# A change to a kernel

A Trainium2 kernel in raw Bass. Each change is traced through the code before it is run; then its result is given, and at the end why.

## The inputs

From the reference program:

~~~python
kernel_name = 'mk_macaron_d1_jaxref_r8_79d78f'
~~~

The reference program's inputs, by name, type and shape:

~~~text
L0_attn_x: float32 [8, 512, 128]
L0_attn_w1_w: float32 [128, 128]
L0_attn_w1_b: float32 [128]
L0_attn_v1_w: float32 [128, 128]
L0_attn_v1_b: float32 [128]
L0_attn_w2_w: float32 [128, 128]
L0_attn_w2_b: float32 [128]
L0_attn_conv_w: float32 [128, 1, 3]
L0_attn_A: float32 [64, 64]
L0_attn_Bm: float32 [64, 128]
L0_attn_Cm: float32 [128, 64]
L0_attn_ln1_g: float32 [128]
L0_attn_ln1_b: float32 [128]
L0_attn_ln2_g: float32 [128]
L0_attn_ln2_b: float32 [128]
L0_attn_ff1_w: float32 [256, 128]
L0_attn_ff1_b: float32 [256]
L0_attn_ff2_w: float32 [128, 256]
L0_attn_ff2_b: float32 [128]
L0_ffn_gate_w: float32 [128, 8]
L0_ffn_gate_b: float32 [8]
L0_ffn_w1: float32 [8, 128, 512]
L0_ffn_b1: float32 [8, 512]
L0_ffn_w2: float32 [8, 512, 128]
L0_ffn_b2: float32 [8, 128]
L0_ffn_ws1: float32 [128, 512]
L0_ffn_bs1: float32 [512]
L0_ffn_ws2: float32 [512, 128]
L0_ffn_bs2: float32 [128]
~~~

## The kernel

This version passes the check below. Parts that the changes do not touch are left out, as marked.

~~~python
from contextlib import ExitStack
import numpy as np
import concourse.bass as bass
from concourse import mybir
F32 = mybir.dt.float32
I32 = mybir.dt.int32
ALU = mybir.AluOpType
ACT = mybir.ActivationFunctionType
AX = mybir.AxisListType
P = 128
TW = 512
SUB = TW // P
EPS = 1e-5
NEG = -3.0e38
CH = 16
RSQRT_SEED = float(0x5F3759DF)
NEWTON = 3
HALF_T = 4
HALF_S = HALF_T * SUB
PAIRS, SINGLES = 16, 7
UNITS = PAIRS + SINGLES
ROWS = PAIRS * 2 * P + SINGLES * P
SHB = HALF_S // 2
W1, V1, W2, F1, F2, BM, CM = 0, 1, 2, 3, 5, 7, 8
class Unit:
    def __init__(self, m, kind, f, h, q, r):
        self.m, self.kind, self.f, self.h, self.q, self.r = m, kind, f, h, q, r
        self.routed = kind == "R"
        self.w = P if self.routed and q >= PAIRS else 2 * P
        self.nb = self.w // P
        self.row = q * 2 * P if q < PAIRS else PAIRS * 2 * P + (q - PAIRS) * P
def main_order():
    parts = [("S", 0, 0, 0, 8), ("S", 0, 1, 0, 4), ("R", 0, 0, 0, UNITS), ("R", 0, 1, 0, UNITS), ("S", 0, 1, 4, 8),
             ("S", 1, 0, 0, 8), ("R", 1, 0, 0, UNITS), ("S", 1, 1, 0, 2), ("R", 1, 1, 0, UNITS), ("S", 1, 1, 2, 8)]
    units, r = [], 0
    for kind, f, h, lo, hi in parts:
        for q in range(lo, hi):
            units.append(Unit(len(units), kind, f, h, q, r if kind == "R" else None))
            r += kind == "R"
    return units
# ... lines 41 to 54 left out
SWEEPS = sweeps()
NSQ = 9
UNIT = main_order()
ROUTED = [u for u in UNIT if u.routed]
PAUSE_AT, PAUSE = 62, 20
GROUP = 4
PACE = {("sc", 0, 0): range(0, 8), ("sc", 0, 1): range(12, 20), ("ga", 0, 0): range(36, 44), ("ga", 0, 1): range(58, 62),
        ("sc", 1, 0): range(62, 69), ("sc", 1, 1): range(87, 94), ("ga", 1, 0): range(96, 104), ("ga", 1, 1): range(120, 124)}
def aux_order():
    aux = {}
    def put(slot, name, *key):
        aux.setdefault(slot, []).append((name,) + key)
    def prepare(f, h, at):
        for t in range(HALF_T):
            put(at + t, "ST", 3 * f, 4 * h + t)
        put(at + 4, "CH", 3 * f, h)
        for t in range(HALF_T):
            put(at + 5 + t, "NM", f, 4 * h + t)
            put(at + 6 + t, "PT", f, 4 * h + t)
            put(at + 7 + t, "PTC", f, 4 * h + t)
        put(at + 11, "GT", f, h)
        put(at + 12, "R1", f, h)
        put(at + 12, "TW", f, h)
        put(at + 13, "CN", f, h)
        put(at + 14, "R2", f, h)
    def mix(h, at):
        for t in range(HALF_T):
            k, s = 4 * h + t, at[t]
            put(s, "CB", 0, k)
            put(s + 1, "ST", 1, k)
            put(s + 1, "CH", 1, k)
            put(s + 2, "NR", k)
            put(s + 4, "T", k)
            put(s + 4, "HT", k)
            put(s + 6, "WV", k)
            put(s + 6, "X1", k)
            put(s + 7, "VZ", k)
            put(s + 7, "CV", k)
            put(s + 8, "TH", k)
            put(s + 8, "VV", k)
            put(s + 9, "XC", k)
            put(s + 11, "BM", k)
            put(s + 11, "UE", k)
    def scan(h, at):
        for n in range(len(SWEEPS)):
            put(at + n, "SW", h, n)
            put(at + n, "SD", h, n)
    def gate(h, at):
        for t in range(HALF_T):
            k, s = 4 * h + t, at + t
            put(s, "CMM", k)
            put(s + 1, "GM", k)
            put(s + 2, "OW", k)
            put(s + 3, "RD", k)
            put(s + 4, "ST", 2, k)
        put(at + 8, "CH", 2, h)
    def feed(h, at):
        for t in range(HALF_T):
            k, s = 4 * h + t, at + t
            put(s, "NR2", k)
            put(s + 1, "T2", k)
            put(s + 2, "HT2", k)
            put(s + 2, "XR", k)
            put(s + 3, "FF1", k)
            put(s + 4, "GE", k)
            put(s + 5, "FF2", k)
            put(s + 6, "XD", k)
# ... lines 122 to 125 left out
    put(32, "WT", 2)
    for l in range(1, NSQ):
        put(32 + 2 * l, "PW", l)
    mix(0, [76, 82, 88, 94])
    scan(0, 107)
    gate(0, 120)
    feed(0, 129)
    prepare(1, 0, 136)
    mix(1, [128, 134, 140, 146])
    scan(1, 159)
    gate(1, 172)
    feed(1, 181)
    prepare(1, 1, 188)
    for t, s in enumerate([238, 243, 248, 253]):
        put(s, "CB", 1, t)
        put(s + 2, "OUT", t)
    return aux
def plan():
    aux = aux_order()
    tick = {2 * u.m + (PAUSE if u.m >= PAUSE_AT else 0): u for u in UNIT}
    steps = []
    for s in range(min(min(aux), 0), max(max(aux), max(tick)) + 4):
        if s in tick:
            u = tick[s]
            after = [("X", u.m + 1)] if u.m + 1 < len(UNIT) and UNIT[u.m + 1].routed else []
            entry = bool(after) and not u.routed
            steps += [("UP", u.m)] + after if entry else after + [("UP", u.m)]
        steps += aux.get(s, [])
        if s - 3 in tick:
            steps.append(("DN", tick[s - 3].m))
    for k in range(HALF_T, 2 * HALF_T):
        steps += [("CB", 1, k), ("OUT", k)]
    return steps
PLAN = plan()
MOMENTS = {step[1:]: n + 1 for n, step in enumerate(p for p in PLAN if p[0] == "CH")}
FILLS = {"PT": 1, "GT": 1, "CN": 1, "WT": 1, "PW": 1, "T": 1, "WV": 2, "BM": 1, "SW": 1, "CMM": 1, "OW": 1, "T2": 1,
         "FF1": 2, "FF2": 1}
FILL = {}
for step in PLAN:
    for part in range(FILLS.get(step[0], 0)):
        FILL[step + (part,)] = (len(FILL) % 4, len(FILL) // 4)
def macaron_kernel(nc, x, w1_w, w1_b, v1_w, v1_b, w2_w, w2_b, conv_w, A, Bm, Cm, ln1_g, ln1_b, ln2_g, ln2_b,
                   ff1_w, ff1_b, ff2_w, ff2_b, gate_w, gate_b, ew1, eb1, ew2, eb2, sw1, sb1, sw2, sb2, out):
    NB, TS, D = x.shape
    E, _, HID = ew1.shape
    HC = HID // P
    NS = NB * SUB
    NE = E + 1
    NST = A.shape[0]
# ... lines 175 to 177 left out
    cols, n_rows, row_loads = {}, 0, []
# ... lines 179 to 184 left out
        cols[name] = n_rows
        row_loads.append((n_rows, n, ap))
        n_rows += n
    xs_dram = [nc.dram_tensor(f"sorted_x{h}_dram", (ROWS, D), F32).ap() for h in range(2)]
    ys_dram = [nc.dram_tensor(f"sorted_y{h}_dram", (ROWS, D), F32).ap() for h in range(2)]
    with ExitStack() as ctx:
        def sb(name, shape, dt=F32):
            return ctx.enter_context(nc.sbuf_tensor(name, shape, dt))
        def sem(name):
            return ctx.enter_context(nc.semaphore(name))
        x_tok = sb("x_tok", [P, NS, D])
        W = sb("W", [P, NE, 2, HID])
        b2bc = sb("b2bc", [P, NE, D])
        XN = sb("XN", [P, NS, D])
        xfT = sb("xfT", [P, NS * P])
        G = sb("G", [P, 3, 2, SUB, D])
        w1r = sb("w1r", [P, 3, HID])
        hf = sb("hf", [P, 2, HC, 2 * P])
        xin = sb("xin", [P, 3, 2, D])
        xb = sb("xb", [P, 2, 2 * P])
        yo = sb("yo", [P, 3, 2, D])
        nrm2 = sb("nrm2", [P, 2, SUB, D])
        hT = sb("hT", [P, 2, TW])
# ... lines 208 to 218 left out
        ident = sb("ident", [P, P])
        before = sb("before", [P, P])
        ones = sb("ones", [P, P])
        rows = sb("rows", [P, P])
        colv = sb("colv", [P, n_rows + 1])
# ... lines 224 to 229 left out
        first = sb("first", [P, E * HALF_S])
# ... lines 231 to 252 left out
        posI = sb("posI", [P, 2, NS], I32)
        stage = G[:, :, :, :, :].rearrange("p a k s d -> p (a k s) d")
        zrow = gel[:, :, :, :].rearrange("p a c t -> p (a c t)")[:, 0:13 * D]
        HA, HB, Y, TX = (ctx.enter_context(nc.psum_tensor(n, [P, TW], F32)) for n in ("HA", "HB", "Y", "TX"))
        Z = [ctx.enter_context(nc.psum_tensor(f"Z{b}", [P, TW], F32)) for b in range(4)]
        def col(name, k=0):
            return colv[:, cols[name] + k:cols[name] + k + 1]
        s_x = [sem(f"x_tile{k}_loaded") for k in range(NB)]
# ... lines 261 to 269 left out
        s_mom = sem("moments_ready")
        s_pb = sem("x_biased")
        s_colv = sem("bias_columns_ready")
        s_rowT = sem("bias_rows_transposed")
        s_wTc = sem("weight_tiles_copied")
        s_tx = sem("x_transposed")
        s_in = [sem(f"xin{b}_loaded") for b in range(3)]
        s_xb = sem("xb_ready")
        s_w1 = [sem(f"w1r{b}_loaded") for b in range(3)]
        s_up = sem("up_banks_filled")
        s_gelu = sem("up_banks_emptied")
        s_y = sem("y_filled")
        s_ev = sem("y_emptied")
        s_yo = [sem(f"yo{b}_stored") for b in range(3)]
        s_sc = [sem(f"half{h}_scattered") for h in range(2)]
        s_ga = [sem(f"tile{t}_gathered") for t in range(HALF_T)]
        s_zfull = [sem(f"aux_bank{b}_filled") for b in range(4)]
        s_zfree = [sem(f"aux_bank{b}_emptied") for b in range(4)]
        s_chain = sem("vector_chain")
        s_nm = sem("half_normalised")
        s_ms = sem("choices_marked")
# ... lines 291 to 303 left out
        s_out = sem("out_stored")
        def filled(eng, *key):
            b, n = FILL[key]
            eng.wait_ge(s_zfull[b], n + 1)
        def emptied(eng, *key):
            b, n = FILL[key]
            eng.wait_ge(s_zfree[b], n + 1)
        def bank(*key):
            return Z[FILL[key][0]]
        def full(*key):
            return s_zfull[FILL[key][0]]
        def free(*key):
            return s_zfree[FILL[key][0]]
        def reserve(eng, *key):
            b, n = FILL[key]
            if n:
                eng.wait_ge(s_zfree[b], n)
        def since(eng, s, v):
            if v > 0:
                eng.wait_ge(s, v)
        def last_up(f, h):
            return 2 * max(u.m for u in UNIT if (u.kind, u.f, u.h) == ("S", f, h)) + 2
        def last_shared(f, h):
            return max(u.m for u in UNIT if (u.kind, u.f, u.h) == ("S", f, h)) + 1
        def first_routed(u):
            return u.routed and u.q == 0
        early = [(gw[:], gate_w), (gb[:], gate_b.rearrange("(a e) -> a e", a=1).to_broadcast([P, E]))]
# ... lines 331 to 343 left out
        def _(sp):
            def load_x(k):
                sp.dma_start(x_tok[:, SUB * k:SUB * (k + 1), :], x_view[:, SUB * k:SUB * (k + 1), :]
                             ).then_inc(s_x[k], 16)
            def load_w(n, s):
                a, b = (sw1, sw2) if n == 0 else (ew1[n - 1], ew2[n - 1])
                sp.dma_start(W[:, n, 0], a).then_inc(s, 16)
                sp.dma_start(W[:, n, 1].rearrange("p (c d) -> p c d", d=D), b.rearrange("(c p) d -> p c d", p=P)
                             ).then_inc(s, 16)
            def zero(h):
                sp.wait_ge(s_cst, 1)
                sp.dma_start(xs_dram[h].rearrange("(p a n) d -> p a (n d)", p=P, a=3),
                             zrow.unsqueeze(1).to_broadcast([P, 3, 13 * D])).then_inc(s_zf[h], 16)
# ... lines 357 to 362 left out
            for dst, src in b2_loads:
                sp.dma_start(dst, src).then_inc(s_b2, 16)
            for n in range(1, NE):
                load_w(n, s_wex)
            zero(1)
            sp.wait_ge(s_cst, 3)
            for dst, src in late:
                sp.dma_start(dst, src).then_inc(s_ld2, 16)
            def rows_in(u):
                if u.q == 0:
                    sp.wait_ge(s_sc[u.h], 16 * 2 * HALF_S * (u.f + 1))
                since(sp, s_tx, u.r - 2)
                sp.dma_start(xin[:, u.r % 3, 0:u.nb],
                             xs_dram[u.h][u.row:u.row + u.w, :].rearrange("(s p) d -> p s d", p=P)
                             ).then_inc(s_in[u.r % 3], 16)
            def rows_out(u):
                if u.f and u.q == 0:
                    sp.wait_ge(s_cb, HALF_T * (u.h + 1))
                sp.wait_ge(s_ev, u.m + 1)
                sp.dma_start(ys_dram[u.h][u.row:u.row + u.w, :].rearrange("(s p) d -> p s d", p=P),
                             yo[:, u.r % 3, 0:u.nb]).then_inc(s_yo[u.r % 3], 16)
            def w1_in(u):
                if first_routed(u):
                    sp.wait_ge(s_eid, 2 * u.f + u.h + 1)
                if u.r == 0:
                    sp.wait_ge(s_wex, 16 * 2 * E)
                e = sp.value_load(eid[0:1, 2 * u.f + u.h, u.q:u.q + 1], min_val=0, max_val=E)
                if u.r >= 3:
                    sp.wait_ge(s_up, 2 * ROUTED[u.r - 3].m + 2)
                sp.dma_start(w1r[:, u.r % 3], W[:, e, 0]).then_inc(s_w1[u.r % 3], 16)
            given = taken = 0
            for name, *key in PLAN:
                if name == "UP":
                    m = key[0]
                    while taken < len(ROUTED) and ROUTED[taken].m <= m + 2:
                        w1_in(ROUTED[taken])
                        taken += 1
                    while given < len(ROUTED) and ROUTED[given].m <= m + 3:
                        rows_in(ROUTED[given])
                        given += 1
                elif name == "DN" and UNIT[key[0]].routed:
                    rows_out(UNIT[key[0]])
                elif name == "OUT":
                    k = key[0]
                    sp.wait_ge(s_cb, NB + k + 1)
                    sp.dma_start(out_view[:, SUB * k:SUB * (k + 1), :], x_tok[:, SUB * k:SUB * (k + 1), :]
                                 ).then_inc(s_out, 16)
            sp.wait_ge(s_out, 16 * NB)
        @block.gpsimd
        def _(pool):
            pool.memset(zrow, 0.0).then_inc(s_cst, 1)
            pool.memset(ident[:], 0.0).then_inc(s_cst, 1)
            pool.memset(pw[:, 0, :], 0.0).then_inc(s_cst, 1)
            pool.memset(ones[:], 1.0).then_inc(s_cst, 1)
            pool.memset(before[:], 1.0).then_inc(s_cst, 1)
            pool.memset(first[:], 1.0).then_inc(s_cst, 1)
            pool.memset(first2[:], 1.0).then_inc(s_cst, 1)
            pool.wait_ge(s_cst, 7)
            nc.gpsimd.affine_select(out=ident[:], in_=ident[:], compare_op=ALU.not_equal, fill=1.0, base=0,
                                    pattern=[[-1, P]], channel_multiplier=1).then_inc(s_id, 1)
            nc.gpsimd.affine_select(out=before[:], in_=before[:], compare_op=ALU.is_gt, fill=0.0, base=0,
                                    pattern=[[1, P]], channel_multiplier=-1).then_inc(s_id, 1)
            for e in range(E):
                pool.memset(rank[:, e:e + 1], float(E - e)).then_inc(s_cst, 1)
            pool.memset(first[:].rearrange("p (e s) -> p e s", e=E)[:, :, 0:1], 0.0).then_inc(s_cst, 1)
            pool.memset(first2[:].rearrange("p (a e) -> p a e", a=2)[:, :, 0:1], 0.0).then_inc(s_cst, 1)
            pool.iota(starts[:, 0:PAIRS], [[2 * P, PAIRS]], base=0, channel_multiplier=0,
                      allow_small_or_imprecise_dtypes=True).then_inc(s_cst, 1)
            pool.iota(starts[:, PAIRS:UNITS], [[P, SINGLES]], base=PAIRS * 2 * P, channel_multiplier=0,
                      allow_small_or_imprecise_dtypes=True).then_inc(s_cst, 1)
            pool.memset(x1p[:], 0.0).then_inc(s_cst, 1)
            pool.wait_ge(s_b2, 16 * len(b2_loads))
            nc.gpsimd.tensor_tensor(b2bc[:, 1:NE], b2bc[:, 1:NE], b2bc[:, 0:1].to_broadcast([P, E, D]),
                                    ALU.add).then_inc(s_b2s, 1)
            def pace(run, n):
                units = PACE[run]
                if n % GROUP == 0 and n // GROUP < len(units):
                    since(pool, s_up, 2 * units[n // GROUP] + 1)
            def rows_of(k, i):
                return bass.IndirectOffsetOnAxis(posI[:, k, i:i + 1], 0)
            def scatter(f, h):
                pool.wait_ge(s_zf[h], 16)
                if f:
                    last = max(u.r for u in ROUTED if (u.f, u.h) == (0, h))
                    for b in range(3):
                        pool.wait_ge(s_in[b], 16 * len([r for r in range(last + 1) if r % 3 == b]))
                pool.wait_ge(s_nm, NB * f + HALF_T * (h + 1))
                pool.wait_ge(s_pos, 2 * f + h + 1)
                for i in range(HALF_S * h, HALF_S * (h + 1)):
                    for k in range(2):
                        pace(("sc", f, h), 2 * (i - HALF_S * h) + k)
                        pool.indirect_dma_start(xs_dram[h][:, :], rows_of(k, i), XN[:, i, :], None
                                                ).then_inc(s_sc[h], 16)
            def gather(f, h):
                last = max(u.r for u in ROUTED if (u.f, u.h) == (f, h))
                for b in range(3):
                    pool.wait_ge(s_yo[b], 16 * len([r for r in range(last + 1) if r % 3 == b]))
                for t in range(HALF_T):
                    j = NB * f + HALF_T * h + t
                    if j == 0:
                        pool.wait_ge(s_wTc, 3)
                    since(pool, s_cb, j - 2)
                    for s in range(SUB):
# ... lines 466 to 469 left out
            def add_bias(h):
                for k in range(HALF_T * h, HALF_T * (h + 1)):
                    pool.wait_ge(s_nr, k + 1)
                    xs = x_tok[:, SUB * k:SUB * (k + 1), :]
                    nc.gpsimd.tensor_tensor(xs, xs, bf2[:].unsqueeze(1).to_broadcast([P, SUB, D]), ALU.add
                                            ).then_inc(s_pb, 1)
            scatter(0, 0)
            scatter(0, 1)
            gather(0, 0)
            pool.wait_ge(s_ld2, 16 * len(late))
            add_bias(0)
            gather(0, 1)
# ... lines 482 to 487 left out
        def _(act):
            for dst, src in early:
                act.dma_start(dst, src).then_inc(s_ld, 16)
            act.wait_ge(s_rowT, 1)
            nc.scalar.activation(colv[:, 0:n_rows], TX[:, 0:n_rows], ACT.Copy).then_inc(s_colv, 1)
            nc.scalar.activation(colv[:, n_rows:n_rows + 1], TX[:, cols["v1_b"]:cols["v1_b"] + 1], ACT.Copy,
                                 scale=0.5).then_inc(s_colv, 1)
            def copy_x(u):
                since(act, s_up, 2 * (u.m - 2) + 2 if u.r >= 2 else 0)
                act.wait_ge(s_tx, u.r + 1)
                nc.scalar.activation(xb[:, u.r % 2, 0:u.w], TX[:, 0:u.w], ACT.Copy).then_inc(s_xb, 1)
            def gelu(u):
                since(act, s_y, u.m - 1)
                if u.m == 0:
                    act.wait_ge(s_colv, 2)
                if first_routed(u):
                    act.wait_ge(s_eid, 2 * u.f + u.h + 1)
                e = act.value_load(eid[0:1, 2 * u.f + u.h, u.q:u.q + 1], min_val=0, max_val=E) if u.routed else None
                for c in range(HC):
                    if c % 2 == 0:
                        act.wait_ge(s_up, 2 * u.m + c // 2 + 1)
                    bias = colv[:, bass.ds(e * HC + (cols["b1"] + c), 1)] if u.routed else col("b1", c)
                    o = (c % 2) * 2 * P
                    ins = nc.scalar.activation(hf[:, u.m % 2, c, 0:u.w], (HA, HB)[c // 2][:, o:o + u.w], ACT.Gelu,
                                               bias=bias)
                    if c % 2:
                        ins.then_inc(s_gelu, 1)
            def normalise(dst, src, k, which, done):
                for s in range(SUB):
                    i = SUB * k + s
                    ins = nc.scalar.activation(dst(s), src[:, i, :], ACT.Identity, scale=rst[:, which, i:i + 1],
                                               bias=nmr[:, which, i:i + 1])
                ins.then_inc(done, 1)
            for name, *key in PLAN:
                if name == "X":
# ... lines 523 to 525 left out
                elif name == "PTC":
# ... lines 527 to 530 left out
                    nc.scalar.activation(xfT[:, k * TW:(k + 1) * TW], bank("PT", f, k, 0)[:], ACT.Copy
                                         ).then_inc(free("PT", f, k, 0), 1)
                elif name == "NM":
                    f, k = key
# ... lines 535 to 560 left out
                elif name == "WT":
# ... lines 562 to 572 left out
                    else:
                        nc.scalar.activation(wT[:, CM], src[:, 0:P], ACT.Copy)
                        nc.scalar.activation(pwT[:, 0], src[:, P:2 * P], ACT.Copy).then_inc(free("WT", b, 0), 1)
                    act.wait_ge(free("WT", b, 0), FILL["WT", b, 0][1] + 1)
                    act.sem_inc(s_wTc, 1)
                elif name == "PW":
# ... lines 579 to 581 left out
                    nc.scalar.activation(pwT[:, l], bank("PW", l, 0)[:, P:2 * P], ACT.Copy
                                         ).then_inc(free("PW", l, 0), 1)
                elif name == "HT":
                    k = key[0]
# ... lines 586 to 588 left out
                    nc.scalar.activation(hT[:, k % 2], bank("T", k, 0)[:], ACT.Identity, scale=col("ln1_g"),
                                         bias=col("ln1_b")).then_inc(free("T", k, 0), 1)
                elif name == "X1":
                    k = key[0]
# ... lines 593 to 596 left out
                    nc.scalar.activation(x1p[:, k % 2, 1:TW + 1], bank("WV", k, 0)[:], ACT.Identity, bias=col("w1_b")
                                         ).then_inc(free("WV", k, 0), 1)
                elif name == "VZ":
                    k = key[0]
                    filled(act, "WV", k, 1)
                    act.wait_ge(s_up, last_up(0, k // HALF_T))
                    since(act, s_vv, k - 1)
                    nc.scalar.activation(xfT[:, k * TW:(k + 1) * TW], bank("WV", k, 1)[:], ACT.Identity,
                                         bias=col("v1_b"))
                    nc.scalar.activation(thv[:, k % 2], bank("WV", k, 1)[:], ACT.Tanh, scale=0.5,
                                         bias=colv[:, n_rows:n_rows + 1]).then_inc(free("WV", k, 1), 1)
                elif name == "TH":
                    k = key[0]
                    act.wait_ge(s_cv, k + 1)
                    since(act, s_xc, k - 1)
                    nc.scalar.activation(thc[:, k % 2], cvb[:, k % 2], ACT.Tanh, scale=0.5).then_inc(s_th, 1)
                elif name == "HT2":
                    k = key[0]
# ... lines 615 to 617 left out
                    nc.scalar.activation(hT2[:, k % 2], bank("T2", k, 0)[:], ACT.Identity, scale=col("ln2_g"),
                                         bias=col("ln2_b")).then_inc(free("T2", k, 0), 1)
                elif name == "GE":
                    k = key[0]
# ... lines 622 to 626 left out
                    for c in range(2):
                        filled(act, "FF1", k, c)
                        nc.scalar.activation(gel[:, k % 2, c], bank("FF1", k, c)[:], ACT.Gelu, bias=col("ff1_b", c)
                                             ).then_inc(free("FF1", k, c), 1)
        @block.vector
        def _(dve):
            TT, TS, TR = nc.vector.tensor_tensor, nc.vector.tensor_scalar, nc.vector.tensor_reduce
            STT, SCAN = nc.vector.scalar_tensor_tensor, nc.vector.tensor_tensor_scan
            chain = [0]
            def count(ins):
                chain[0] += 1
                ins.then_inc(s_chain, 1)
            def link(ins):
                count(ins)
                dve.wait_ge(s_chain, chain[0])
            def evacuate(u):
                y = Y[:, 0:u.w].rearrange("p (s d) -> p s d", d=D)
                if u.routed:
                    if first_routed(u):
                        dve.wait_ge(s_eid, 2 * u.f + u.h + 1)
                    e = dve.value_load(eid[0:1, 2 * u.f + u.h, u.q:u.q + 1], min_val=0, max_val=E)
                    if u.r == 0:
                        dve.wait_ge(s_b2s, 1)
                    since(dve, s_yo[u.r % 3], 16 * (u.r // 3))
                    dve.wait_ge(s_y, u.m + 1)
                    TT(yo[:, u.r % 3, 0:u.nb], y, b2bc[:, bass.ds(e, 1), :].to_broadcast([P, u.nb, D]), ALU.add
                       ).then_inc(s_ev, 1)
                else:
                    i = HALF_S * u.h + 2 * u.q
                    if u.f:
                        emptied(dve, "FF2", i // SUB, 0)
                    dve.wait_ge(s_y, u.m + 1)
                    STT(x_tok[:, i:i + 2, :], y, 0.5, x_tok[:, i:i + 2, :], ALU.mult, ALU.add).then_inc(s_ev, 1)
            def moments(r, both):
                n = 2 if both else 1
                st = stats
                count(TT(lnt[:, 0, r], st[:, r, 1], st[:, r, 4], ALU.add))
                count(TT(lnt[:, 1, r], st[:, r, 1], st[:, r, 4], ALU.subtract))
                link(TT(lnt[:, 2, r], st[:, r, 2], st[:, r, 5], ALU.add))
                count(TS(mean[:, r], lnt[:, 0, r], 0.5, None, ALU.mult))
                link(STT(lnt[:, 3, r], lnt[:, 1, r], 0.25, lnt[:, 1, r], ALU.mult, ALU.mult))
                link(STT(lnt[:, 4, r], lnt[:, 2, r], 1.0 / D, lnt[:, 3, r], ALU.mult, ALU.add))
                if both:
                    count(TS(ve[:, 1, r], lnt[:, 4, r], 1.0 + EPS, EPS * EPS, ALU.mult, ALU.add))
                link(TS(ve[:, 0, r], lnt[:, 4, r], EPS, None, ALU.add))
                v, y0, sq, vy = ve[:, 0:n, r], ny[:, 0, 0:n, r], ny[:, 1, 0:n, r], ny[:, 2, 0:n, r]
                link(TS(y0.bitcast(I32), v.bitcast(I32), -0.5, RSQRT_SEED, ALU.mult, ALU.add))
                for i in range(NEWTON):
                    link(TT(sq, y0, y0, ALU.mult))
                    link(STT(vy, sq, -0.5, v, ALU.mult, ALU.mult))
                    link(STT(rst[:, 0:n, r] if i == NEWTON - 1 else y0, vy, 1.5, y0, ALU.add, ALU.mult))
                length = r.stop - r.start
                STT(nmr[:, 0:n, r], rst[:, 0:n, r], -1.0, mean[:, r].unsqueeze(1).to_broadcast([P, n, length]),
                    ALU.mult, ALU.mult).then_inc(s_mom, 1)
                if both:
                    link(TT(ratio[:, 0, r], ve[:, 1, r], rst[:, 1, r], ALU.mult))
                    count(TT(ratio[:, 1, r], ratio[:, 0, r], rst[:, 0, r], ALU.mult))
            ex3 = lambda a: a.unsqueeze(2).to_broadcast([P, HALF_S, E])
            tok3 = lambda a: a.unsqueeze(1).to_broadcast([P, HALF_S, E])
            def pick(m, key, sel):
                link(TR(m[:], lt[:], AX.X, ALU.max))
                link(TT(ta[:], lt[:], ex3(m[:]), ALU.is_equal))
                link(TT(tb[:], ta[:], tok3(rank[:]), ALU.mult))
                link(TR(key[:], tb[:], AX.X, ALU.max))
                link(TT(sel[:], tok3(rank[:]), ex3(key[:]), ALU.is_equal))
# ... lines 692 to 754 left out
            def combine(f, k):
                j = NB * f + k
                h, t = k // HALF_T, k % HALF_T
                dve.wait_ge(s_ga[t], 16 * 2 * SUB * (2 * f + h + 1))
                dve.wait_ge(s_ev, last_shared(f, h))
                if t == 0:
                    dve.wait_ge(s_chain, chain[0])
                for c in range(2):
                    for s in range(SUB):
                        i = SUB * k + s
                        ins = STT(x_tok[:, i, :], G[:, j % 3, c, s, :], wab[:, c, i:i + 1], x_tok[:, i, :], ALU.mult,
                                  ALU.add)
                    ins.then_inc(s_cb if c else s_cb0, 1)
                    if c == 0:
                        dve.wait_ge(s_cb0, j + 1)
            for name, *key in PLAN:
# ... lines 771 to 833 left out
                elif name == "RD":
                    k = key[0]
                    filled(dve, "OW", k, 0)
                    for s in range(SUB):
                        i = SUB * k + s
                        ins = STT(XN[:, i, :], XN[:, i, :], ratio[:, 1, i:i + 1], bank("OW", k, 0)[:, s * P:(s + 1) * P],
                                  ALU.mult, ALU.add)
                    ins.then_inc(free("OW", k, 0), 1)
                elif name == "XR":
                    k = key[0]
# ... lines 844 to 846 left out
                elif name == "XD":
# ... lines 848 to 851 left out
                    TT(xs, xs, bank("FF2", k, 0)[:].rearrange("p (s d) -> p s d", d=D), ALU.add
                       ).then_inc(free("FF2", k, 0), 1)
        @block.tensor
        def _(pe):
            MM, TR = nc.tensor.matmul, nc.tensor.transpose
            pe.wait_ge(s_id, 2)
            pe.wait_ge(s_ld, 16 * len(early))
            TR(TX[:, 0:n_rows], rows[0:n_rows, :], ident[0:n_rows, 0:n_rows]).then_inc(s_rowT, 1)
            def turn_x(u):
                pe.wait_ge(s_in[u.r % 3], 16 * (u.r // 3 + 1))
                since(pe, s_xb, u.r)
                if u.r == 0:
                    pe.wait_ge(s_colv, 2)
                for s in range(u.nb):
                    ins = TR(TX[:, s * P:(s + 1) * P], xin[:, u.r % 3, s, :], ident[:])
                ins.then_inc(s_tx, 1)
            def up(u):
                if u.m == 0:
                    pe.wait_ge(s_wsh, 32)
                if u.routed:
                    pe.wait_ge(s_xb, u.r + 1)
                    pe.wait_ge(s_w1[u.r % 3], 16 * (u.r // 3 + 1))
                    w, xt = w1r[:, u.r % 3], xb[:, u.r % 2, 0:u.w]
                else:
                    i = HALF_S * u.h + 2 * u.q
                    emptied(pe, "PT", u.f, i // SUB, 0)
                    w, xt = W[:, 0, 0], xfT[:, i * P:(i + 2) * P]
                for c in range(HC):
                    if c % 2 == 0:
                        since(pe, s_gelu, 2 * (u.m - 1) + c // 2 + 1)
                    o = (c % 2) * 2 * P
                    ins = MM((HA, HB)[c // 2][:, o:o + u.w], w[:, c * P:(c + 1) * P], xt, start=True, stop=True)
                    if c % 2:
                        ins.then_inc(s_up, 1)
            def down(u):
                if first_routed(u):
                    pe.wait_ge(s_eid, 2 * u.f + u.h + 1)
                if u.r == 0:
                    pe.wait_ge(s_wex, 16 * 2 * E)
                e = pe.value_load(eid[0:1, 2 * u.f + u.h, u.q:u.q + 1], min_val=0, max_val=E) if u.routed else 0
                pe.wait_ge(s_gelu, 2 * u.m + 2)
                since(pe, s_ev, u.m)
                for s in range(u.nb):
                    for c in range(HC):
                        ins = MM(Y[:, s * P:(s + 1) * P], hf[:, u.m % 2, c, s * P:(s + 1) * P],
                                 W[:, e, 1, c * P:(c + 1) * P], start=c == 0, stop=c == HC - 1)
                ins.then_inc(s_y, 1)
            def turn(name, key, src):
                reserve(pe, name, *key, 0)
                for s in range(SUB):
                    ins = TR(bank(name, *key, 0)[:, s * P:(s + 1) * P], src(s), ident[:])
                ins.then_inc(full(name, *key, 0), 1)
            for name, *key in PLAN:
                if name == "X":
# ... lines 906 to 1029 left out
_INS = ['L0_attn_x', 'L0_attn_w1_w', 'L0_attn_w1_b', 'L0_attn_v1_w', 'L0_attn_v1_b', 'L0_attn_w2_w', 'L0_attn_w2_b',
# ... lines 1031 to 1034 left out
_OUTS = [((8, 512, 128), 'float32')]
def kernel(**inputs):
# ... lines 1037 to 1042 left out
    for name in _INS:
        a = _np.ascontiguousarray(inputs[name])
        arrays[f"in_{name}_dram"] = a
        args.append(nc.dram_tensor(f"in_{name}_dram", a.shape, _mybir.dt.from_np(a.dtype), kind="ExternalInput").ap())
    for i, (shape, dtype) in enumerate(_OUTS):
        dt = _mybir.dt.from_np(_np.dtype(dtype))
        args.append(nc.dram_tensor(f"out_{i}_dram", shape, dt, kind="ExternalOutput").ap())
# ... lines 1050 to 1054 left out
~~~

## The check

Each version is built for the chip and then run in the instruction-level simulator with its race detector on. The run must end, and the outputs must be finite and agree with the reference within bounds. A version can fail by a data race, a semaphore race, a deadlock, NaN or inf, wrong values, a read of memory that it has not written, or a refusal by the build. The simulator fills memory that was never written with NaN and refuses most reads of bytes that still belong to an earlier tile.

## Change 1, to the kernel above

~~~diff
--- before.py
+++ after.py
@@ -13,6 +13,7 @@
 EPS = 1e-5
 NEG = -3.0e38
 CH = 16
+NI, NXB, NW, NH = 4, 3, 4, 3
 RSQRT_SEED = float(0x5F3759DF)
 NEWTON = 3
 HALF_T = 4
@@ -56,7 +57,7 @@
 NSQ = 9
 UNIT = main_order()
 ROUTED = [u for u in UNIT if u.routed]
-PAUSE_AT, PAUSE = 62, 20
+PAUSE_AT, PAUSE = 62, 26
 GROUP = 4
 PACE = {("sc", 0, 0): range(0, 8), ("sc", 0, 1): range(12, 20), ("ga", 0, 0): range(36, 44), ("ga", 0, 1): range(58, 62),
         ("sc", 1, 0): range(62, 69), ("sc", 1, 1): range(87, 94), ("ga", 1, 0): range(96, 104), ("ga", 1, 1): range(120, 124)}
@@ -126,44 +127,59 @@
     put(32, "WT", 2)
     for l in range(1, NSQ):
         put(32 + 2 * l, "PW", l)
-    mix(0, [76, 82, 88, 94])
-    scan(0, 107)
-    gate(0, 120)
-    feed(0, 129)
-    prepare(1, 0, 136)
-    mix(1, [128, 134, 140, 146])
-    scan(1, 159)
-    gate(1, 172)
-    feed(1, 181)
-    prepare(1, 1, 188)
-    for t, s in enumerate([238, 243, 248, 253]):
+    mix(0, [82, 88, 94, 100])
+    scan(0, 113)
+    gate(0, 126)
+    feed(0, 135)
+    prepare(1, 0, 142)
+    mix(1, [134, 140, 146, 152])
+    scan(1, 165)
+    gate(1, 178)
+    feed(1, 187)
+    prepare(1, 1, 194)
+    for t, s in enumerate([246, 251, 256, 261]):
         put(s, "CB", 1, t)
         put(s + 2, "OUT", t)
     return aux
+TICK = {2 * u.m + (PAUSE if u.m >= PAUSE_AT else 0): u for u in UNIT}
+def entry(m):
+    return m < len(UNIT) and UNIT[m].routed and not UNIT[m - 1].routed
 def plan():
     aux = aux_order()
-    tick = {2 * u.m + (PAUSE if u.m >= PAUSE_AT else 0): u for u in UNIT}
-    steps = []
-    for s in range(min(min(aux), 0), max(max(aux), max(tick)) + 4):
+    tick = TICK
+    steps = [("ROW",)]
+    for s in range(min(min(aux), 0), max(max(aux), max(tick)) + 6):
         if s in tick:
             u = tick[s]
-            after = [("X", u.m + 1)] if u.m + 1 < len(UNIT) and UNIT[u.m + 1].routed else []
-            entry = bool(after) and not u.routed
-            steps += [("UP", u.m)] + after if entry else after + [("UP", u.m)]
+            if entry(u.m + 1):
+                steps += [("UP", u.m), ("X", u.m + 1), ("X", u.m + 2)]
+            else:
+                if u.routed and u.m + 2 < len(UNIT) and UNIT[u.m + 2].routed:
+                    steps.append(("X", u.m + 2))
+                steps.append(("UP", u.m))
         steps += aux.get(s, [])
-        if s - 3 in tick:
-            steps.append(("DN", tick[s - 3].m))
+        if s - 5 in tick:
+            steps.append(("DN", tick[s - 5].m))
     for k in range(HALF_T, 2 * HALF_T):
         steps += [("CB", 1, k), ("OUT", k)]
     return steps
 PLAN = plan()
 MOMENTS = {step[1:]: n + 1 for n, step in enumerate(p for p in PLAN if p[0] == "CH")}
-FILLS = {"PT": 1, "GT": 1, "CN": 1, "WT": 1, "PW": 1, "T": 1, "WV": 2, "BM": 1, "SW": 1, "CMM": 1, "OW": 1, "T2": 1,
-         "FF1": 2, "FF2": 1}
-FILL = {}
-for step in PLAN:
-    for part in range(FILLS.get(step[0], 0)):
-        FILL[step + (part,)] = (len(FILL) % 4, len(FILL) // 4)
+BANKS = 8
+FILLS = {"ROW": ("ROW",), "X": ("X",), "UP": ("UP", "UP"), "DN": ("DN",), "PT": ("PTC",), "GT": ("R1",), "CN": ("R2",), "WT": ("WT",), "PW": ("PW",), "T": ("HT",),
+         "WV": ("X1", "VZ"), "BM": ("UE",), "SW": ("SD",), "CMM": ("GM",), "OW": ("RD",), "T2": ("HT2",),
+         "FF1": ("GE", "GE"), "FF2": ("XD",)}
+def banks():
+    at = {step: n for n, step in enumerate(PLAN)}
+    read, count, out = [-1] * BANKS, [0] * BANKS, {}
+    for n, step in enumerate(PLAN):
+        for part, reader in enumerate(FILLS.get(step[0], ())):
+            b = min(range(BANKS), key=lambda b: read[b])
+            assert read[b] <= n
+            out[step + (part,)] = (b, count[b])
+            read[b], count[b] = at[(reader,) + step[1:]] + part / 2, count[b] + 1
+    return out
+FILL = banks()
 def macaron_kernel(nc, x, w1_w, w1_b, v1_w, v1_b, w2_w, w2_b, conv_w, A, Bm, Cm, ln1_g, ln1_b, ln2_g, ln2_b,
                    ff1_w, ff1_b, ff2_w, ff2_b, gate_w, gate_b, ew1, eb1, ew2, eb2, sw1, sb1, sw2, sb2, out):
     NB, TS, D = x.shape
@@ -198,10 +214,10 @@
         XN = sb("XN", [P, NS, D])
         xfT = sb("xfT", [P, NS * P])
         G = sb("G", [P, 3, 2, SUB, D])
-        w1r = sb("w1r", [P, 3, HID])
-        hf = sb("hf", [P, 2, HC, 2 * P])
-        xin = sb("xin", [P, 3, 2, D])
-        xb = sb("xb", [P, 2, 2 * P])
+        w1r = sb("w1r", [P, NW, HID])
+        hf = sb("hf", [P, NH, HC, 2 * P])
+        xin = sb("xin", [P, NI, 2, D])
+        xb = sb("xb", [P, NXB, 2 * P])
         yo = sb("yo", [P, 3, 2, D])
         nrm2 = sb("nrm2", [P, 2, SUB, D])
         hT = sb("hT", [P, 2, TW])
@@ -253,8 +269,7 @@
         posI = sb("posI", [P, 2, NS], I32)
         stage = G[:, :, :, :, :].rearrange("p a k s d -> p (a k s) d")
         zrow = gel[:, :, :, :].rearrange("p a c t -> p (a c t)")[:, 0:13 * D]
-        HA, HB, Y, TX = (ctx.enter_context(nc.psum_tensor(n, [P, TW], F32)) for n in ("HA", "HB", "Y", "TX"))
-        Z = [ctx.enter_context(nc.psum_tensor(f"Z{b}", [P, TW], F32)) for b in range(4)]
+        Z = [ctx.enter_context(nc.psum_tensor(f"Z{b}", [P, TW], F32)) for b in range(BANKS)]
         def col(name, k=0):
             return colv[:, cols[name] + k:cols[name] + k + 1]
         s_x = [sem(f"x_tile{k}_loaded") for k in range(NB)]
@@ -270,21 +285,14 @@
         s_mom = sem("moments_ready")
         s_pb = sem("x_biased")
         s_colv = sem("bias_columns_ready")
-        s_rowT = sem("bias_rows_transposed")
         s_wTc = sem("weight_tiles_copied")
-        s_tx = sem("x_transposed")
-        s_in = [sem(f"xin{b}_loaded") for b in range(3)]
-        s_xb = sem("xb_ready")
-        s_w1 = [sem(f"w1r{b}_loaded") for b in range(3)]
-        s_up = sem("up_banks_filled")
-        s_gelu = sem("up_banks_emptied")
-        s_y = sem("y_filled")
-        s_ev = sem("y_emptied")
+        s_in = [sem(f"xin{b}_loaded") for b in range(NI)]
+        s_w1 = [sem(f"w1r{b}_loaded") for b in range(NW)]
         s_yo = [sem(f"yo{b}_stored") for b in range(3)]
         s_sc = [sem(f"half{h}_scattered") for h in range(2)]
         s_ga = [sem(f"tile{t}_gathered") for t in range(HALF_T)]
-        s_zfull = [sem(f"aux_bank{b}_filled") for b in range(4)]
-        s_zfree = [sem(f"aux_bank{b}_emptied") for b in range(4)]
+        s_zfull = [sem(f"bank{b}_filled") for b in range(BANKS)]
+        s_zfree = [sem(f"bank{b}_emptied") for b in range(BANKS)]
         s_chain = sem("vector_chain")
         s_nm = sem("half_normalised")
         s_ms = sem("choices_marked")
@@ -321,10 +329,8 @@
         def since(eng, s, v):
             if v > 0:
                 eng.wait_ge(s, v)
-        def last_up(f, h):
-            return 2 * max(u.m for u in UNIT if (u.kind, u.f, u.h) == ("S", f, h)) + 2
         def last_shared(f, h):
-            return max(u.m for u in UNIT if (u.kind, u.f, u.h) == ("S", f, h)) + 1
+            return max(u.m for u in UNIT if (u.kind, u.f, u.h) == ("S", f, h))
         def first_routed(u):
             return u.routed and u.q == 0
         early = [(gw[:], gate_w), (gb[:], gate_b.rearrange("(a e) -> a e", a=1).to_broadcast([P, E]))]
@@ -371,14 +377,15 @@
             def rows_in(u):
                 if u.q == 0:
                     sp.wait_ge(s_sc[u.h], 16 * 2 * HALF_S * (u.f + 1))
-                since(sp, s_tx, u.r - 2)
-                sp.dma_start(xin[:, u.r % 3, 0:u.nb],
+                if u.r >= NI:
+                    filled(sp, "X", ROUTED[u.r - NI].m, 0)
+                sp.dma_start(xin[:, u.r % NI, 0:u.nb],
                              xs_dram[u.h][u.row:u.row + u.w, :].rearrange("(s p) d -> p s d", p=P)
-                             ).then_inc(s_in[u.r % 3], 16)
+                             ).then_inc(s_in[u.r % NI], 16)
             def rows_out(u):
                 if u.f and u.q == 0:
                     sp.wait_ge(s_cb, HALF_T * (u.h + 1))
-                sp.wait_ge(s_ev, u.m + 1)
+                emptied(sp, "DN", u.m, 0)
                 sp.dma_start(ys_dram[u.h][u.row:u.row + u.w, :].rearrange("(s p) d -> p s d", p=P),
                              yo[:, u.r % 3, 0:u.nb]).then_inc(s_yo[u.r % 3], 16)
             def w1_in(u):
@@ -387,17 +394,22 @@
                 if u.r == 0:
                     sp.wait_ge(s_wex, 16 * 2 * E)
                 e = sp.value_load(eid[0:1, 2 * u.f + u.h, u.q:u.q + 1], min_val=0, max_val=E)
-                if u.r >= 3:
-                    sp.wait_ge(s_up, 2 * ROUTED[u.r - 3].m + 2)
-                sp.dma_start(w1r[:, u.r % 3], W[:, e, 0]).then_inc(s_w1[u.r % 3], 16)
+                if u.r >= NW:
+                    filled(sp, "UP", ROUTED[u.r - NW].m, 1)
+                sp.dma_start(w1r[:, u.r % NW], W[:, e, 0]).then_inc(s_w1[u.r % NW], 16)
+            def lead(u):
+                first = u.m
+                while first and UNIT[first - 1].routed:
+                    first -= 1
+                return max(u.m - 3, first - 1)
             given = taken = 0
             for name, *key in PLAN:
                 if name == "UP":
                     m = key[0]
-                    while taken < len(ROUTED) and ROUTED[taken].m <= m + 2:
+                    while taken < len(ROUTED) and ROUTED[taken].m <= m + 3:
                         w1_in(ROUTED[taken])
                         taken += 1
-                    while given < len(ROUTED) and ROUTED[given].m <= m + 3:
+                    while given < len(ROUTED) and lead(ROUTED[given]) <= m:
                         rows_in(ROUTED[given])
                         given += 1
                 elif name == "DN" and UNIT[key[0]].routed:
@@ -437,15 +449,15 @@
             def pace(run, n):
                 units = PACE[run]
                 if n % GROUP == 0 and n // GROUP < len(units):
-                    since(pool, s_up, 2 * units[n // GROUP] + 1)
+                    filled(pool, "UP", units[n // GROUP], 0)
             def rows_of(k, i):
                 return bass.IndirectOffsetOnAxis(posI[:, k, i:i + 1], 0)
             def scatter(f, h):
                 pool.wait_ge(s_zf[h], 16)
                 if f:
                     last = max(u.r for u in ROUTED if (u.f, u.h) == (0, h))
-                    for b in range(3):
-                        pool.wait_ge(s_in[b], 16 * len([r for r in range(last + 1) if r % 3 == b]))
+                    for b in range(NI):
+                        pool.wait_ge(s_in[b], 16 * len([r for r in range(last + 1) if r % NI == b]))
                 pool.wait_ge(s_nm, NB * f + HALF_T * (h + 1))
                 pool.wait_ge(s_pos, 2 * f + h + 1)
                 for i in range(HALF_S * h, HALF_S * (h + 1)):
@@ -488,30 +500,34 @@
         def _(act):
             for dst, src in early:
                 act.dma_start(dst, src).then_inc(s_ld, 16)
-            act.wait_ge(s_rowT, 1)
-            nc.scalar.activation(colv[:, 0:n_rows], TX[:, 0:n_rows], ACT.Copy).then_inc(s_colv, 1)
-            nc.scalar.activation(colv[:, n_rows:n_rows + 1], TX[:, cols["v1_b"]:cols["v1_b"] + 1], ACT.Copy,
-                                 scale=0.5).then_inc(s_colv, 1)
+            filled(act, "ROW", 0)
+            rowT = bank("ROW", 0)
+            nc.scalar.activation(colv[:, 0:n_rows], rowT[:, 0:n_rows], ACT.Copy).then_inc(s_colv, 1)
+            nc.scalar.activation(colv[:, n_rows:n_rows + 1], rowT[:, cols["v1_b"]:cols["v1_b"] + 1], ACT.Copy,
+                                 scale=0.5).then_inc(free("ROW", 0), 1)
             def copy_x(u):
-                since(act, s_up, 2 * (u.m - 2) + 2 if u.r >= 2 else 0)
-                act.wait_ge(s_tx, u.r + 1)
-                nc.scalar.activation(xb[:, u.r % 2, 0:u.w], TX[:, 0:u.w], ACT.Copy).then_inc(s_xb, 1)
+                if u.r >= NXB:
+                    filled(act, "UP", ROUTED[u.r - NXB].m, 1)
+                filled(act, "X", u.m, 0)
+                nc.scalar.activation(xb[:, u.r % NXB, 0:u.w], bank("X", u.m, 0)[:, 0:u.w], ACT.Copy
+                                     ).then_inc(free("X", u.m, 0), 1)
             def gelu(u):
-                since(act, s_y, u.m - 1)
+                if u.m >= NH:
+                    filled(act, "DN", u.m - NH, 0)
                 if u.m == 0:
-                    act.wait_ge(s_colv, 2)
+                    act.wait_ge(s_colv, 1)
                 if first_routed(u):
                     act.wait_ge(s_eid, 2 * u.f + u.h + 1)
                 e = act.value_load(eid[0:1, 2 * u.f + u.h, u.q:u.q + 1], min_val=0, max_val=E) if u.routed else None
                 for c in range(HC):
                     if c % 2 == 0:
-                        act.wait_ge(s_up, 2 * u.m + c // 2 + 1)
+                        filled(act, "UP", u.m, c // 2)
                     bias = colv[:, bass.ds(e * HC + (cols["b1"] + c), 1)] if u.routed else col("b1", c)
                     o = (c % 2) * 2 * P
-                    ins = nc.scalar.activation(hf[:, u.m % 2, c, 0:u.w], (HA, HB)[c // 2][:, o:o + u.w], ACT.Gelu,
-                                               bias=bias)
+                    ins = nc.scalar.activation(hf[:, u.m % NH, c, 0:u.w], bank("UP", u.m, c // 2)[:, o:o + u.w],
+                                               ACT.Gelu, bias=bias)
                     if c % 2:
-                        ins.then_inc(s_gelu, 1)
+                        ins.then_inc(free("UP", u.m, c // 2), 1)
             def normalise(dst, src, k, which, done):
                 for s in range(SUB):
                     i = SUB * k + s
@@ -599,7 +615,7 @@
                 elif name == "VZ":
                     k = key[0]
                     filled(act, "WV", k, 1)
-                    act.wait_ge(s_up, last_up(0, k // HALF_T))
+                    filled(act, "UP", last_shared(0, k // HALF_T), 1)
                     since(act, s_vv, k - 1)
                     nc.scalar.activation(xfT[:, k * TW:(k + 1) * TW], bank("WV", k, 1)[:], ACT.Identity,
                                          bias=col("v1_b"))
@@ -640,7 +656,7 @@
                 count(ins)
                 dve.wait_ge(s_chain, chain[0])
             def evacuate(u):
-                y = Y[:, 0:u.w].rearrange("p (s d) -> p s d", d=D)
+                y = bank("DN", u.m, 0)[:, 0:u.w].rearrange("p (s d) -> p s d", d=D)
                 if u.routed:
                     if first_routed(u):
                         dve.wait_ge(s_eid, 2 * u.f + u.h + 1)
@@ -648,15 +664,15 @@
                     if u.r == 0:
                         dve.wait_ge(s_b2s, 1)
                     since(dve, s_yo[u.r % 3], 16 * (u.r // 3))
-                    dve.wait_ge(s_y, u.m + 1)
+                    filled(dve, "DN", u.m, 0)
                     TT(yo[:, u.r % 3, 0:u.nb], y, b2bc[:, bass.ds(e, 1), :].to_broadcast([P, u.nb, D]), ALU.add
-                       ).then_inc(s_ev, 1)
+                       ).then_inc(free("DN", u.m, 0), 1)
                 else:
                     i = HALF_S * u.h + 2 * u.q
                     if u.f:
                         emptied(dve, "FF2", i // SUB, 0)
-                    dve.wait_ge(s_y, u.m + 1)
-                    STT(x_tok[:, i:i + 2, :], y, 0.5, x_tok[:, i:i + 2, :], ALU.mult, ALU.add).then_inc(s_ev, 1)
+                    filled(dve, "DN", u.m, 0)
+                    STT(x_tok[:, i:i + 2, :], y, 0.5, x_tok[:, i:i + 2, :], ALU.mult, ALU.add).then_inc(free("DN", u.m, 0), 1)
             def moments(r, both):
                 n = 2 if both else 1
                 st = stats
@@ -756,7 +772,7 @@
                 j = NB * f + k
                 h, t = k // HALF_T, k % HALF_T
                 dve.wait_ge(s_ga[t], 16 * 2 * SUB * (2 * f + h + 1))
-                dve.wait_ge(s_ev, last_shared(f, h))
+                emptied(dve, "DN", last_shared(f, h), 0)
                 if t == 0:
                     dve.wait_ge(s_chain, chain[0])
                 for c in range(2):
@@ -856,46 +872,46 @@
             MM, TR = nc.tensor.matmul, nc.tensor.transpose
             pe.wait_ge(s_id, 2)
             pe.wait_ge(s_ld, 16 * len(early))
-            TR(TX[:, 0:n_rows], rows[0:n_rows, :], ident[0:n_rows, 0:n_rows]).then_inc(s_rowT, 1)
+            TR(bank("ROW", 0)[:, 0:n_rows], rows[0:n_rows, :], ident[0:n_rows, 0:n_rows]
+               ).then_inc(full("ROW", 0), 1)
             def turn_x(u):
-                pe.wait_ge(s_in[u.r % 3], 16 * (u.r // 3 + 1))
-                since(pe, s_xb, u.r)
-                if u.r == 0:
-                    pe.wait_ge(s_colv, 2)
+                pe.wait_ge(s_in[u.r % NI], 16 * (u.r // NI + 1))
+                reserve(pe, "X", u.m, 0)
                 for s in range(u.nb):
-                    ins = TR(TX[:, s * P:(s + 1) * P], xin[:, u.r % 3, s, :], ident[:])
-                ins.then_inc(s_tx, 1)
+                    ins = TR(bank("X", u.m, 0)[:, s * P:(s + 1) * P], xin[:, u.r % NI, s, :], ident[:])
+                ins.then_inc(full("X", u.m, 0), 1)
             def up(u):
                 if u.m == 0:
                     pe.wait_ge(s_wsh, 32)
                 if u.routed:
-                    pe.wait_ge(s_xb, u.r + 1)
-                    pe.wait_ge(s_w1[u.r % 3], 16 * (u.r // 3 + 1))
-                    w, xt = w1r[:, u.r % 3], xb[:, u.r % 2, 0:u.w]
+                    emptied(pe, "X", u.m, 0)
+                    pe.wait_ge(s_w1[u.r % NW], 16 * (u.r // NW + 1))
+                    w, xt = w1r[:, u.r % NW], xb[:, u.r % NXB, 0:u.w]
                 else:
                     i = HALF_S * u.h + 2 * u.q
                     emptied(pe, "PT", u.f, i // SUB, 0)
                     w, xt = W[:, 0, 0], xfT[:, i * P:(i + 2) * P]
                 for c in range(HC):
                     if c % 2 == 0:
-                        since(pe, s_gelu, 2 * (u.m - 1) + c // 2 + 1)
+                        reserve(pe, "UP", u.m, c // 2)
                     o = (c % 2) * 2 * P
-                    ins = MM((HA, HB)[c // 2][:, o:o + u.w], w[:, c * P:(c + 1) * P], xt, start=True, stop=True)
+                    ins = MM(bank("UP", u.m, c // 2)[:, o:o + u.w], w[:, c * P:(c + 1) * P], xt, start=True, stop=True)
                     if c % 2:
-                        ins.then_inc(s_up, 1)
+                        ins.then_inc(full("UP", u.m, c // 2), 1)
             def down(u):
                 if first_routed(u):
                     pe.wait_ge(s_eid, 2 * u.f + u.h + 1)
                 if u.r == 0:
                     pe.wait_ge(s_wex, 16 * 2 * E)
                 e = pe.value_load(eid[0:1, 2 * u.f + u.h, u.q:u.q + 1], min_val=0, max_val=E) if u.routed else 0
-                pe.wait_ge(s_gelu, 2 * u.m + 2)
-                since(pe, s_ev, u.m)
+                emptied(pe, "UP", u.m, 0)
+                emptied(pe, "UP", u.m, 1)
+                reserve(pe, "DN", u.m, 0)
                 for s in range(u.nb):
                     for c in range(HC):
-                        ins = MM(Y[:, s * P:(s + 1) * P], hf[:, u.m % 2, c, s * P:(s + 1) * P],
+                        ins = MM(bank("DN", u.m, 0)[:, s * P:(s + 1) * P], hf[:, u.m % NH, c, s * P:(s + 1) * P],
                                  W[:, e, 1, c * P:(c + 1) * P], start=c == 0, stop=c == HC - 1)
-                ins.then_inc(s_y, 1)
+                ins.then_inc(full("DN", u.m, 0), 1)
             def turn(name, key, src):
                 reserve(pe, name, *key, 0)
                 for s in range(SUB):
~~~

### Trace

1. The diff, hunk by hunk.
 - Constants `NI, NXB, NW, NH = 4, 3, 4, 3`; `PAUSE` 20 to 26.
 - `mix`, `scan`, `gate`, `feed`, `prepare` for the later phases move by 6 slots, the last `CB`/`OUT` by 8.
 - `plan()`: `("ROW",)` first, X two units ahead, `DN` 5 ticks after `UP` instead of 3, range end +6.
 - `FILLS` names readers; `banks()` assigns 8 PSUM banks.
 - `w1r`, `hf`, `xin`, `xb` get one more slot each. HA, HB, Y, TX become Z0..Z7.
 - `s_rowT`, `s_tx`, `s_xb`, `s_up`, `s_gelu`, `s_y`, `s_ev` go; bank full/free semaphores replace them.
 - SP, Pool, ACT, DVE and PE waits are rewritten; `last_shared` loses its `+ 1`; `s_colv` now ends at 1.

2. Unit numbering. S 0..7, S 8..11, R 12..34, R 35..57, S 58..61, S 62..69, R 70..92, S 93..94, R 95..117, S 118..123. Is every X emitted exactly once? `entry(12)` at UP 11 gives X12, X13. UP 12 is preceded by X14, and so on to X57 before UP 55. UP 56 and 57 add none, since 58 and 59 are shared. UP 69 gives X70, X71; UP 90 gives X92; UP 94 gives X95, X96; UP 115 gives X117. Each occurs once, before its UP.

3. Last DN. TICK of 123 is 246+26=272 and DN falls at 277. The range ends at 272+6=278, exclusive, so 277 is inside. All `DN` keys exist.

4. `banks()` by hand. ROW: all `read` are -1, so bank 0, count 0, `read[0]=0`. The following fills take banks 1 to 7, then the one read earliest. Reader keys have the same tails: `PT f k`/`PTC f k`, `SW h n`/`SD h n`, `CMM k`/`GM k`, `FF1 k`/`GE k`. No KeyError follows. The longest printed hold is one tick (PT, GT, CN, CMM, FF1, WV part 1), so few banks are pending at once and `assert read[b] <= n` has slack with eight. Whether GM, R1, R2, UE and SD really hold the freeing instruction is in left-out lines (kernel), and no guess is made.

5. Can a bank be overwritten early or a count be met by the wrong increment? PE fill number n waits `s_zfree[b] >= n`, and each new fill carries one full and one free increment. ACT and DVE both increment a `s_zfree[b]`, but the next increment needs the next fill, which PE issues only after the previous free. The counts are a strict chain. This also keeps PE and a reader off one bank together, which the Trainium skill's PSUM page requires.

6. Deadlock on banks: PE at step n waits for a reader at a plan position at most n. Readers take PLAN in order. UP m on ACT waits `filled("DN", m-3)`, tick 2m-1, before UP m at 2m. With the pause the gap only widens. No cycle there.

7. `hf`: slot m%3. gelu m rewrites the slot of m-3, after DN m-3 filled. `down` waits both UP parts emptied, so all four chunks are written. `start` on each down group opens after the prior group stopped, within one bank.

8. `xb`: slot r%3. X of m+2 sits before UP m and waits `filled("UP", m-1, 1)`, whose step is earlier. Part 1 full comes after part 0's matmuls, as matmuls complete in program order (the Trainium skill's TensorE page). `up` waits `emptied("X", m)` before reading.

9. `xin`: `rows_in` of r waits `filled("X", r-4)`. `lead(12)` = max(9, 11) = 11, and 13, 14 also give 11; 15 gives 12. X12 and X13 follow UP 11, X14 precedes UP 12: loads are queued by then. Middle: unit 40 loads at UP 37, waits X36 (emitted before UP 34), and X40 stands before UP 38. Entry 95: lead = 94; X95 follows UP 94. Its wait `s_in[r%4]` counts r//4+1, and only one DMA per slot is in flight because r+4 waits for X r, which itself waited for the load.

10. `w1r`: unit m is loaded at UP m-3, waiting UP of r-4, which is at most m-4. Now it waits `s_eid` one unit sooner: unit 95 at UP 92, tick 210; `R2` of `prepare(1,1,194)` is at 208. Unit 70 at UP 67, tick 160; R2 at 156. For units 12 and 35 the preparation slots are left out (aux_order); scatters paced at UP 0..7 and 12..19 need positions well before UP 9 and 32.

11. Pool pacing. Scatter (1,0) waits at most UP 68; `rows_in(70)` stands at UP 69. Scatter (1,1) waits UP 93; `rows_in(95)` at UP 94. No loop. Gather (0,0) needs DN 34 at 73 and UP up to 43 (tick 86). CB 0..3 stand at 82, 88, 94, 100, their tiles needing UP 37, 39, 41, 43 at ticks 74, 78, 82, 86. Gather (0,1) needs UP 61 (122) and DN 57 (119), CB at 134. Gather (1,0): DN 92 at 215, UP 103 at 232, CB at 246. All behind. The remaining Pool calls are partly left out (kernel).

12. Shared unit timing. UP 62 at 150 needs PTC(1,0) at 149; UP 64 at 154 needs PTC(1,1) at 150. UP 93 at 212 needs PTC(1,4) at 201. Evacuate DN 62 at 155 needs XD 0 at 141; DN 93 at 217 needs XD 4 at 193.

13. `last_shared` without `+ 1`: now used as a unit key. Combine waits `emptied("DN", 61)` where `s_ev >= 62` stood; DN 61 is at 127, CB(0,4) at 134. Are DN 58..60 covered, now that their increments sit on other banks? VectorE is strict FIFO, and the reader waits for the last writer's completion on that queue, as `normalise` does with one increment after four instructions. VZ waits UP 61 at 122, VZ 4 at 141: xfT is read out.

14. `s_colv`: the first ACTIVATE writes the bias columns and gives 1, which gelu 0 awaits. The halved column is counted only in `free("ROW", 0)`. Is it ordered before VZ reads it on the same queue? PE refills bank 0 only after `s_zfree[0] >= 1`, and ACT waits on later PE fills long before slot 89. So it is ordered. ROW's bank refill waits for that second ACTIVATE too.

15. `yo` stays at three: `rows_out` waits `emptied("DN")`, and evacuate waits the store of r-3, whose SP step, at most DN m-3, is earlier. `s_cb >= 4` before DN 70 (171): CB 3 at 100; `>= 8` before DN 95 (221): CB 7 at 152.

16. Space. SBUF grows by 2048+4096+1024+1024 = 8192 bytes per partition; the total cannot be formed from the printed lines. PSUM is eight 2 KiB tensors, as before. `first` inside `lead` is a local name and harms nothing.

17. Weighing. No printed line leads to a failure. The riskiest new access is ACT writing `xb` while PE is two units behind, closed by `filled(act, "UP", ROUTED[u.r - NXB].m, 1)`. What remains is the unseen SBUF total and unseen reader steps of the bank map. A pass is the forecast.

Verdict before the run: it passes the check (chance of passing: 85 in 100).

### Result

The version passed the check. It also gave the right result on a Trainium2 chip.

## Why change 1 passed

A near version failed with a data race:

~~~text
PsumBankConflict: PSUM bank conflict (core 0): PE WRITE(Y) and the earlier DVE READ(Y) both use PSUM bank 0, partitions 0-31, and nothing orders them: the earlier instruction is DVE instruction #120 and engine PE is only synchronized with DVE instructions through #119.
[cut]
~~~

From that version to this one (the hunks that bear on the fault; 6 others are left out):

~~~diff
--- before.py
+++ after.py
@@ -166,6 +166,6 @@
 PLAN = plan()
 MOMENTS = {step[1:]: n + 1 for n, step in enumerate(p for p in PLAN if p[0] == "CH")}
-BANKS = 6
-FILLS = {"UP": ("UP", "UP"), "PT": ("PTC",), "GT": ("R1",), "CN": ("R2",), "WT": ("WT",), "PW": ("PW",), "T": ("HT",),
+BANKS = 8
+FILLS = {"ROW": ("ROW",), "X": ("X",), "UP": ("UP", "UP"), "DN": ("DN",), "PT": ("PTC",), "GT": ("R1",), "CN": ("R2",), "WT": ("WT",), "PW": ("PW",), "T": ("HT",),
          "WV": ("X1", "VZ"), "BM": ("UE",), "SW": ("SD",), "CMM": ("GM",), "OW": ("RD",), "T2": ("HT2",),
          "FF1": ("GE", "GE"), "FF2": ("XD",)}
@@ -270,5 +270,4 @@
         stage = G[:, :, :, :, :].rearrange("p a k s d -> p (a k s) d")
         zrow = gel[:, :, :, :].rearrange("p a c t -> p (a c t)")[:, 0:13 * D]
-        Y, TX = (ctx.enter_context(nc.psum_tensor(n, [P, 2, 2 * P], F32)) for n in ("Y", "TX"))
         Z = [ctx.enter_context(nc.psum_tensor(f"Z{b}", [P, TW], F32)) for b in range(BANKS)]
         def col(name, k=0):
@@ -659,5 +657,5 @@
                 dve.wait_ge(s_chain, chain[0])
             def evacuate(u):
-                y = Y[:, u.m % 2, 0:u.w].rearrange("p (s d) -> p s d", d=D)
+                y = bank("DN", u.m, 0)[:, 0:u.w].rearrange("p (s d) -> p s d", d=D)
                 if u.routed:
                     if first_routed(u):
@@ -667,13 +665,13 @@
                         dve.wait_ge(s_b2s, 1)
                     since(dve, s_yo[u.r % 3], 16 * (u.r // 3))
-                    dve.wait_ge(s_y, u.m + 1)
+                    filled(dve, "DN", u.m, 0)
                     TT(yo[:, u.r % 3, 0:u.nb], y, b2bc[:, bass.ds(e, 1), :].to_broadcast([P, u.nb, D]), ALU.add
-                       ).then_inc(s_ev, 1)
+                       ).then_inc(free("DN", u.m, 0), 1)
                 else:
                     i = HALF_S * u.h + 2 * u.q
                     if u.f:
                         emptied(dve, "FF2", i // SUB, 0)
-                    dve.wait_ge(s_y, u.m + 1)
-                    STT(x_tok[:, i:i + 2, :], y, 0.5, x_tok[:, i:i + 2, :], ALU.mult, ALU.add).then_inc(s_ev, 1)
+                    filled(dve, "DN", u.m, 0)
+                    STT(x_tok[:, i:i + 2, :], y, 0.5, x_tok[:, i:i + 2, :], ALU.mult, ALU.add).then_inc(free("DN", u.m, 0), 1)
             def moments(r, both):
                 n = 2 if both else 1
@@ -875,18 +873,17 @@
             pe.wait_ge(s_id, 2)
             pe.wait_ge(s_ld, 16 * len(early))
-            TR(TX[:, 0, 0:n_rows], rows[0:n_rows, :], ident[0:n_rows, 0:n_rows]).then_inc(s_rowT, 1)
+            TR(bank("ROW", 0)[:, 0:n_rows], rows[0:n_rows, :], ident[0:n_rows, 0:n_rows]
+               ).then_inc(full("ROW", 0), 1)
             def turn_x(u):
                 pe.wait_ge(s_in[u.r % NI], 16 * (u.r // NI + 1))
-                since(pe, s_xb, u.r - 1)
-                if u.r == 0:
-                    pe.wait_ge(s_colv, 2)
+                reserve(pe, "X", u.m, 0)
                 for s in range(u.nb):
-                    ins = TR(TX[:, u.r % 2, s * P:(s + 1) * P], xin[:, u.r % NI, s, :], ident[:])
-                ins.then_inc(s_tx, 1)
+                    ins = TR(bank("X", u.m, 0)[:, s * P:(s + 1) * P], xin[:, u.r % NI, s, :], ident[:])
+                ins.then_inc(full("X", u.m, 0), 1)
             def up(u):
                 if u.m == 0:
                     pe.wait_ge(s_wsh, 32)
                 if u.routed:
-                    pe.wait_ge(s_xb, u.r + 1)
+                    emptied(pe, "X", u.m, 0)
                     pe.wait_ge(s_w1[u.r % NW], 16 * (u.r // NW + 1))
                     w, xt = w1r[:, u.r % NW], xb[:, u.r % NXB, 0:u.w]
@@ -910,10 +907,10 @@
                 emptied(pe, "UP", u.m, 0)
                 emptied(pe, "UP", u.m, 1)
-                since(pe, s_ev, u.m - 1)
+                reserve(pe, "DN", u.m, 0)
                 for s in range(u.nb):
                     for c in range(HC):
-                        ins = MM(Y[:, u.m % 2, s * P:(s + 1) * P], hf[:, u.m % NH, c, s * P:(s + 1) * P],
+                        ins = MM(bank("DN", u.m, 0)[:, s * P:(s + 1) * P], hf[:, u.m % NH, c, s * P:(s + 1) * P],
                                  W[:, e, 1, c * P:(c + 1) * P], start=c == 0, stop=c == HC - 1)
-                ins.then_inc(s_y, 1)
+                ins.then_inc(full("DN", u.m, 0), 1)
             def turn(name, key, src):
                 reserve(pe, name, *key, 0)
~~~

The easiest place to break was the down projection's output. In the near version `Y` had shape `[P, 2, 2 * P]` in F32. Its two halves are 2 x 256 x 4 = 2048 bytes, exactly one PSUM bank.

`since(pe, s_ev, u.m - 1)` let PE write half `u.m % 2` while `evacuate` of unit m-1 could still be reading the other half. The columns are disjoint but the bank is the same. That is the message: PE WRITE(Y) against DVE READ(Y) in bank 0, with PE synchronized only through DVE #119 and the reader being #120, one evacuation short. The Trainium skill's PSUM page gives the rule: guard by bank and quadrant, not by address.

Here each `DN` fill takes one whole 2 KiB tensor from `banks()`. `reserve(pe, "DN", u.m, 0)` waits until every earlier fill of that bank has been emptied, and `.then_inc(free("DN", u.m, 0), 1)` sits on the reading instruction itself. Running ahead now means another bank.

The near version's `TX` had the same shape and the slack wait `since(pe, s_xb, u.r - 1)`, so it was likely exposed too; no run shows that. `reserve(pe, "X", u.m, 0)` closes it.

The trace in hindsight. The forecast was right. Step 5 decided it: fills and frees of a bank form a strict chain, so PE and a reader are never in one bank at the same time, which is exactly what the near version lacked for `Y`. Step 7 places the down groups in one reserved bank.

No step's conclusion is false. The list in step 4 is incomplete: `OW`, `T2` and `FF2` are also held for one tick, so its longest hold stands. The recount agrees: last `DN` at 277 against an end of 278, `R2` at 208 before the wait at 210, `R2` at 156 before 160, and 8192 bytes of SBUF growth.

Step 4 left the freeing instructions of `GM`, `R1`, `R2`, `UE` and `SD` open, step 10 the early preparation slots, step 11 the rest of the Pool calls, and step 16 the SBUF total. The passing run settles these for the checker; the correct chip run agrees for the tested case.

To carry over. When a PSUM accumulator is double-buffered or moved into a bank pool, compute whether the two buffers share a 2 KiB bank, and check that the writer's wait covers the last reader of the whole bank, not just of its own half.
